# A change to a kernel

A Trainium2 kernel in Tile for eight cores. Each change is traced through the code before it is run; then its result is given, and at the end why.

## The inputs

From the reference program:

~~~python
kernel_name = 'mk_xattn_seq_d2_seqx_r4_e73dd4'
~~~

The reference program's inputs, by name, type and shape, before any split over the cores:

~~~text
x: bfloat16 [64, 128, 320]
ctx_768: bfloat16 [64, 128, 192]
L0_xattn_Wq: bfloat16 [320, 320]
L0_xattn_Wk: bfloat16 [192, 320]
L0_xattn_Wv: bfloat16 [192, 320]
L0_xattn_Wq_ca: bfloat16 [4, 320]
L0_xattn_Wk_ca: bfloat16 [192, 320]
L0_xattn_Wv_ca: bfloat16 [192, 320]
L0_xattn_Wout: bfloat16 [320, 320]
L0_xattn_b_out: bfloat16 [320]
L1_xattn_n1_g: bfloat16 [320]
L1_xattn_n1_b: bfloat16 [320]
L1_xattn_q1: bfloat16 [320, 320]
L1_xattn_k1: bfloat16 [320, 320]
L1_xattn_v1: bfloat16 [320, 320]
L1_xattn_o1_w: bfloat16 [320, 320]
L1_xattn_o1_b: bfloat16 [320]
L1_xattn_n2_g: bfloat16 [320]
L1_xattn_n2_b: bfloat16 [320]
L1_xattn_q2: bfloat16 [320, 320]
L1_xattn_k2: bfloat16 [192, 320]
L1_xattn_v2: bfloat16 [192, 320]
L1_xattn_o2_w: bfloat16 [320, 320]
L1_xattn_o2_b: bfloat16 [320]
L1_xattn_n3_g: bfloat16 [320]
L1_xattn_n3_b: bfloat16 [320]
L1_xattn_ff_w1: bfloat16 [320, 2560]
L1_xattn_ff_b1: bfloat16 [2560]
L1_xattn_ff_w2: bfloat16 [1280, 320]
L1_xattn_ff_b2: bfloat16 [320]
~~~

## The kernel

This version passes the check below.

~~~python
import concourse.bass as bass
import concourse.tile as tile
from concourse import mybir
from contextlib import ExitStack
F32 = mybir.dt.float32
BF = mybir.dt.bfloat16
AF = mybir.ActivationFunctionType
OP = mybir.AluOpType
AX = mybir.AxisListType
NB = 8
D = 320
DP = 384
C = 192
CP = 256
K3 = (0, 1, 2)
K2 = (0, 1)
SC0 = 40.0 ** -0.5
SC1 = 16.0 ** -0.5
RLO = 1e-30
RHI = 1e30
def input_shard_spec():
    ax = ("core_a", "core_b", "hbm")
    return {"x": (ax, None, None), "ctx_768": (ax, None, None)}
def kernel(tc: tile.TileContext, ins: dict, outs: list) -> None:
    nc = tc.nc
    out = outs[0]
    ins = {k: v[tuple(slice(None) for _ in v.shape)] for k, v in ins.items()}
    es = ExitStack()
    with es:
        cp = es.enter_context(tc.tile_pool(name="const", bufs=1))
        wp = es.enter_context(tc.tile_pool(name="work", bufs=2))
        att = ExitStack()
        ap_ = att.enter_context(tc.tile_pool(name="attc", bufs=1))
        ps = es.enter_context(tc.psum_pool(name="ps", bufs=1))
        def mm_ps(shape, dt=F32, name="mm"):
            return ps.tile(shape, dt, name=name, tag="mm", bufs=4)
        def ev(eng, o, i):
            if eng == "v":
                nc.vector.tensor_copy(out=o, in_=i)
            elif eng == "s":
                nc.scalar.copy(out=o, in_=i)
            else:
                nc.gpsimd.tensor_copy(out=o, in_=i)
        xg, cg = [], []
        for g in range(2):
            xg.append(ap_.tile([128, 4, DP], BF, name=f"x_in{g}"))
            cg.append(ap_.tile([128, 4, CP], BF, name=f"c_in{g}"))
        def load_act(g):
            nc.sync.dma_start(out=cg[g][:, :, 0:C], in_=ins["ctx_768"][4 * g : 4 * g + 4].rearrange("b s d -> s b d"))
            nc.scalar.dma_start(out=xg[g][:, :, 0:D], in_=ins["x"][4 * g : 4 * g + 4].rearrange("b s d -> s b d"))
        def alloc_w(name, rows, cols, pad=0, pool=None):
            return (pool or ap_).tile([128, (rows + 127) // 128, cols + pad], BF, name="w_" + name)
        def load_w(t, name, rows, cols, e0, e1):
            full = rows // 128
            src = ins[name]
            e0.dma_start(out=t[:, 0:full, 0:cols], in_=src[0 : full * 128, :].rearrange("(c p) n -> p c n", p=128))
            rem = rows - full * 128
            if rem:
                e1.dma_start(out=t[0:rem, full, 0:cols], in_=src[full * 128 : rows, :])
        wq = wp.tile([128, 3, DP], BF, name="w_wq", tag="bq")
        wk = wp.tile([128, 2, D], BF, name="w_wk", tag="bk")
        wv = alloc_w("wv", C, D)
        wqca = ap_.tile([4, DP], BF, name="wqca")
        wkca = alloc_w("wkca", C, D, 64)
        wvca = alloc_w("wvca", C, D, 64)
        wout = alloc_w("wout", D, D)
        q1 = alloc_w("q1", D, D, 64)
        k1 = alloc_w("k1", D, D, 64)
        v1 = alloc_w("v1", D, D)
        o1 = alloc_w("o1", D, D)
        q2 = alloc_w("q2", D, D, 64)
        k2 = alloc_w("k2", C, D, 64)
        v2 = alloc_w("v2", C, D)
        o2 = alloc_w("o2", D, D)
        w1 = alloc_w("w1", D, 2560, pool=cp)
        w2 = alloc_w("w2", 1280, D, pool=cp)
        vecs = cp.tile([6, DP], BF, name="vecs")
        b2bc = cp.tile([128, D], BF, name="b2bc")
        ident = cp.tile([128, 128], BF, name="ident")
        nc.gpsimd.memset(ident[:], 1.0)
        nc.gpsimd.affine_select(out=ident[:], in_=ident[:], pattern=[[-1, 128]], compare_op=OP.is_equal,
                                fill=0.0, base=0, channel_multiplier=1)
        nc.vector.memset(cg[0][:, :, C:CP], 0.0)
        nc.vector.memset(xg[0][:, :, D:DP], 0.0)
        nc.vector.memset(wk[64:128, 1, :], 0.0)
        nc.vector.memset(wq[64:128, 2, :], 0.0)
        nc.vector.memset(wqca[:, D:DP], 0.0)
        nc.vector.memset(cg[1][:, :, C:CP], 0.0)
        nc.vector.memset(xg[1][:, :, D:DP], 0.0)
        for t in (wv, wkca, wvca, k2, v2):
            nc.vector.memset(t[64:128, 1, :], 0.0)
        nc.vector.memset(wq[:, :, D:DP], 0.0)
        for t in (wkca, wvca):
            nc.vector.memset(t[:, :, D:DP], 0.0)
        for t in (wout, q1, k1, v1, o1, q2, o2, w1):
            nc.vector.memset(t[64:128, 2, :], 0.0)
        nc.vector.memset(vecs[:, D:DP], 0.0)
        load_act(0)
        load_w(wk, "L0_xattn_Wk", C, D, nc.sync, nc.sync)
        load_w(wq, "L0_xattn_Wq", D, D, nc.scalar, nc.scalar)
        nc.scalar.dma_start(out=wqca[:, 0:D], in_=ins["L0_xattn_Wq_ca"])
        load_w(wv, "L0_xattn_Wv", C, D, nc.sync, nc.sync)
        load_act(1)
        load_w(wkca, "L0_xattn_Wk_ca", C, D, nc.sync, nc.sync)
        load_w(wvca, "L0_xattn_Wv_ca", C, D, nc.sync, nc.sync)
        load_w(wout, "L0_xattn_Wout", D, D, nc.sync, nc.sync)
        load_w(q1, "L1_xattn_q1", D, D, nc.sync, nc.sync)
        load_w(k1, "L1_xattn_k1", D, D, nc.sync, nc.sync)
        load_w(v1, "L1_xattn_v1", D, D, nc.sync, nc.sync)
        load_w(o1, "L1_xattn_o1_w", D, D, nc.sync, nc.sync)
        load_w(k2, "L1_xattn_k2", C, D, nc.sync, nc.sync)
        load_w(v2, "L1_xattn_v2", C, D, nc.sync, nc.sync)
        load_w(q2, "L1_xattn_q2", D, D, nc.sync, nc.sync)
        load_w(o2, "L1_xattn_o2_w", D, D, nc.sync, nc.sync)
        load_w(w1, "L1_xattn_ff_w1", D, 2560, nc.sync, nc.sync)
        load_w(w2, "L1_xattn_ff_w2", 1280, D, nc.sync, nc.sync)
        def load_small():
            nc.gpsimd.dma_start(out=wout[64:65, 2, 0:D], in_=ins["L0_xattn_b_out"].unsqueeze(0))
            for i, n in enumerate(["n1_g", "n1_b", "n2_g", "n2_b", "n3_g", "n3_b"]):
                nc.gpsimd.dma_start(out=vecs[i : i + 1, 0:D], in_=ins["L1_xattn_" + n].unsqueeze(0))
            nc.gpsimd.dma_start(out=o1[64:65, 2, 0:D], in_=ins["L1_xattn_o1_b"].unsqueeze(0))
            nc.gpsimd.dma_start(out=o2[64:65, 2, 0:D], in_=ins["L1_xattn_o2_b"].unsqueeze(0))
            nc.gpsimd.dma_start(out=w1[64:65, 2, :], in_=ins["L1_xattn_ff_b1"].unsqueeze(0))
            nc.gpsimd.dma_start(out=b2bc[:], in_=ins["L1_xattn_ff_b2"].unsqueeze(0).to_broadcast([128, D]))
        neghalf = cp.tile([128, 4], F32, name="neghalf")
        nc.vector.memset(neghalf[:], -0.5)
        sel4 = ap_.tile([128, 4], BF, name="sel4")
        nc.gpsimd.memset(sel4[:], 1.0)
        nc.gpsimd.affine_select(out=sel4[:], in_=sel4[:], pattern=[[-1, 4]], compare_op=OP.is_equal,
                                fill=0.0, base=-124, channel_multiplier=1)
        rsel = ap_.tile([128, 4, 4, 8, 4], BF, name="rsel")
        nc.vector.memset(rsel[:], 0.0)
        for b in range(4):
            nc.vector.tensor_copy(out=rsel[:, b, b], in_=sel4[:].unsqueeze(1).to_broadcast([128, 8, 4]))
        hmask = ap_.tile([128, 8], F32, name="hmask")
        hm4 = ap_.tile([128, 8, 4], F32, name="hm4")
        nc.gpsimd.memset(hm4[:], 1.0)
        nc.gpsimd.affine_select(out=hm4[:], in_=hm4[:], pattern=[[-4, 8], [-32, 4]], compare_op=OP.is_ge,
                                fill=0.0, base=0, channel_multiplier=1)
        nc.gpsimd.affine_select(out=hm4[:], in_=hm4[:], pattern=[[4, 8], [32, 4]], compare_op=OP.is_ge,
                                fill=0.0, base=3, channel_multiplier=-1)
        nc.vector.tensor_reduce(out=hmask[:], in_=hm4[:], op=OP.add, axis=AX.X)
        hm = ap_.tile([128, 3, 8], F32, name="hm")
        nc.gpsimd.memset(hm[:], 1.0)
        nc.gpsimd.affine_select(out=hm[:], in_=hm[:], pattern=[[128, 3], [-40, 8]], compare_op=OP.is_ge,
                                fill=0.0, base=0, channel_multiplier=1)
        nc.gpsimd.affine_select(out=hm[:], in_=hm[:], pattern=[[-128, 3], [40, 8]], compare_op=OP.is_ge,
                                fill=0.0, base=39, channel_multiplier=-1)
        par4 = ap_.tile([128, 4], F32, name="par4")
        nc.gpsimd.memset(par4[:], 1.0)
        nc.gpsimd.affine_select(out=par4[:], in_=par4[:], pattern=[[-32, 4]], compare_op=OP.is_ge,
                                fill=0.0, base=0, channel_multiplier=1)
        nc.gpsimd.affine_select(out=par4[:], in_=par4[:], pattern=[[32, 4]], compare_op=OP.is_ge,
                                fill=0.0, base=15, channel_multiplier=-1)
        par = ap_.tile([128, 2], F32, name="par")
        nc.vector.tensor_reduce(out=par[:, 0:1], in_=par4[:], op=OP.add, axis=AX.X)
        nc.vector.tensor_scalar(out=par[:, 1:2], in0=par[:, 0:1], scalar1=-1.0, scalar2=1.0, op0=OP.mult, op1=OP.add)
        va0 = [ap_.tile([128, 4, 8, 41], BF, name=f"va0_{g}") for g in range(2)]
        xa = [ap_.tile([128, 4, 8, 41], BF, name=f"xa_{g}") for g in range(2)]
        va1 = [ap_.tile([128, 4, 20, 17], BF, name=f"va1_{g}") for g in range(2)]
        va2 = [ap_.tile([128, 4, 20, 17], BF, name=f"va2_{g}") for g in range(2)]
        vwm = [ap_.tile([128, 4, D], BF, name=f"vwm_{g}") for g in range(2)]
        gts = [ap_.tile([128, 128], BF, name=f"gt_{g}") for g in range(2)]
        abuf = [ap_.tile([128, 4, DP], BF, name=f"a_{g}") for g in range(2)]
        lnh = [cp.tile([128, 4, DP], BF, name=f"lnh_{g}") for g in range(2)]
        yb = [cp.tile([128, 4, D], F32, name=f"y_{g}") for g in range(2)]
        hTs = [cp.tile([128, 3, 512], BF, name=f"h3T{g}") for g in range(2)]
        rcs = cp.tile([128, 2, 4, 56], F32, name="rcs")
        ones = cp.tile([128, 128], BF, name="ones")
        nc.vector.memset(ones[:], 1.0)
        for g in range(2):
            nc.vector.memset(xa[g][:, :, :, 40:41], 1.0)
            nc.vector.memset(va0[g][:, :, :, 40:41], 1.0)
            nc.vector.memset(vwm[g][:], 0.0)
            for t in (abuf[g], lnh[g]):
                nc.vector.memset(t[:, :, D:DP], 0.0)
                nc.vector.memset(t[:, :, D : D + 1], 1.0)
            nc.vector.memset(va1[g][:, :, :, 16:17], 1.0)
            nc.vector.memset(va2[g][:, :, :, 16:17], 1.0)
        def t3():
            return wp.tile([128, 3, 512], BF, name="T", tag="T3", bufs=3)
        def tr_b(src, dst, b, n, eng):
            p = mm_ps([128, n, 128], BF)
            for c in range(n):
                nc.tensor.transpose(p[:, c, :], src[:, b, 128 * c : 128 * c + 128], ident[:])
            ev(eng, dst[:, :, 128 * b : 128 * b + 128], p[:])
        def proj_T(w, ks, lo, src):
            p = mm_ps([128, 512])
            for c in ks:
                nc.tensor.matmul(p[:], lhsT=w[:, c, lo : lo + 128], rhs=src[:, c, :], start=(c == 0), stop=(c == ks[-1]))
            return p
        def proj_v(w, ks, src, dst, nh, dh, b, eng):
            p = mm_ps([128, D])
            for c in ks:
                nc.tensor.matmul(p[:], lhsT=src[:, c, 128 * b : 128 * b + 128], rhs=w[:, c, 0:D],
                                 start=(c == 0), stop=(c == ks[-1]))
            ev(eng, dst[:, b, :, 0:dh], p[:].rearrange("p (h d) -> p h d", h=nh))
        def s_tile():
            return ps.tile([128, 512], F32, name="s", tag="s", bufs=4)
        exps = []
        def p_tile(long):
            return wp.tile([128, 512], BF, name="pT", tag="pM" if long else "pT", bufs=8 if long else 14)
        def exp_tile(s, nk, scale, long=False):
            t = p_tile(long)
            exps.append(nc.scalar.activation(out=t[0:nk, :], in_=s[0:nk, :], func=AF.Exp, scale=scale))
            return t
        def safe_tile(items, nk, scale, long=False):
            s = s_tile()
            for i, (q, k) in enumerate(items):
                nc.tensor.matmul(s[:, 128 * i : 128 * i + nk], lhsT=q, rhs=k, start=True, stop=True)
            sv = s[:].rearrange("p (i k) -> p i k", i=4)[:, :, 0:nk]
            mx = wp.tile([128, 4], F32, name="smx", tag="smx")
            nc.vector.tensor_reduce(out=mx[:], in_=sv, op=OP.max, axis=AX.X)
            d = wp.tile([128, 4, 128], F32, name="sd", tag="sd")
            nc.vector.tensor_tensor(out=d[:, :, 0:nk], in0=sv, in1=mx[:].unsqueeze(2).to_broadcast([128, 4, nk]),
                                    op=OP.subtract)
            e = wp.tile([128, 4, 128], BF, name="se", tag="se", bufs=1)
            nc.scalar.activation(out=e[:, :, 0:nk], in_=d[:, :, 0:nk], func=AF.Exp, scale=scale)
            p = mm_ps([128, 512], BF)
            for i in range(4):
                nc.tensor.transpose(p[0:nk, 128 * i : 128 * i + 128], e[:, i, 0:nk], ident[:])
            t = p_tile(long)
            nc.vector.tensor_copy(out=t[0:nk, :], in_=p[0:nk, :])
            return t
        def pv(slots, nk, va, b, nh, dh, dst, rc):
            o = ps.tile([128, nh, dh + 1], F32, name="pv", tag="mm", bufs=4)
            for h in range(nh):
                t, off = slots[(b, h)]
                nc.tensor.matmul(o[:, h, :], lhsT=t[0:nk, off : off + 128], rhs=va[0:nk, b, h, :], start=True, stop=True)
            nc.vector.reciprocal(out=rc, in_=o[:, :, dh])
            nc.vector.tensor_tensor(out=dst[:, b, 0:D].rearrange("p (h d) -> p h d", h=nh), in0=o[:, :, 0:dh],
                                    in1=rc.unsqueeze(2).to_broadcast([128, nh, dh]), op=OP.mult)
        def ln_b(g, b):
            y, h = yb[g][:, b, :], lnh[g]
            st = wp.tile([128, 6], F32, name="st", tag="st", bufs=8)
            mv = wp.tile([128, 2], F32, name="mv", tag="mv", bufs=8)
            rs = wp.tile([128, 1], F32, name="rs", tag="rs", bufs=8)
            nc.vector.bn_stats(out=st[:], in_=y)
            nc.vector.bn_aggr(out=mv[:], in_=st[:])
            ve = wp.tile([128, 1], F32, name="ve", tag="ve", bufs=8)
            nc.gpsimd.tensor_scalar(out=ve[:], in0=mv[:, 1:2], scalar1=1.0, scalar2=1e-5, op0=OP.mult, op1=OP.add)
            nc.gpsimd.tensor_tensor(out=rs[:], in0=ve[:], in1=neghalf[:, 0:1], op=OP.pow)
            nc.vector.tensor_scalar(out=h[:, b, 0:D], in0=y, scalar1=mv[:, 0:1], scalar2=rs[:, 0:1],
                                    op0=OP.subtract, op1=OP.mult)
        def ln3_tr(g, q):
            p = mm_ps([128, 3, 2, 128], BF)
            for e in range(2):
                for c in range(3):
                    nc.tensor.transpose(p[:, c, e, :], lnh[g][:, 2 * q + e, 128 * c : 128 * c + 128], ident[:])
            for c in range(3):
                dst = hTs[g][:, c, 256 * q : 256 * q + 256].rearrange("p (e s) -> p e s", e=2)
                if c == 1:
                    nc.vector.tensor_scalar(out=dst, in0=p[:, c], scalar1=gv[:, c, 4:5], scalar2=gv[:, c, 5:6],
                                            op0=OP.mult, op1=OP.add)
                else:
                    nc.scalar.activation(out=dst, in_=p[:, c], func=AF.Identity, scale=gv[:, c, 4:5], bias=gv[:, c, 5:6])
        def ln_tr(g, b):
            tr_b(lnh[g], hTs[g], b, 3, "s")
        def outproj_b(g, b, aT, w, resid, extra=None):
            p = mm_ps([128, D])
            for c in K3:
                nc.tensor.matmul(p[:], lhsT=aT[:, c, 128 * b : 128 * b + 128], rhs=w[:, c, 0:D],
                                 start=(c == 0), stop=(c == 2 and extra is None))
            if extra is not None:
                nc.tensor.matmul(p[:], lhsT=extra[0][:], rhs=extra[1][:, b, :], start=False, stop=True)
            nc.vector.tensor_tensor(out=yb[g][:, b, :], in0=p[:], in1=resid[:, b, 0:D], op=OP.add)
            ln_b(g, b)
        wqp = ap_.tile([128, 3, 8, 64], BF, name="wqp")
        wkp = ap_.tile([128, 2, 8, 64], BF, name="wkp")
        nc.gpsimd.memset(wkp[:, :, :, 40:64], 0.0)
        nc.gpsimd.memset(wqp[:, :, :, 40:64], 0.0)
        for c in K2:
            nc.vector.tensor_copy(out=wkp[:, c, :, 0:40], in_=wk[:, c, :].rearrange("p (h d) -> p h d", h=8))
        for c in K3:
            nc.vector.tensor_copy(out=wqp[:, c, :, 0:40], in_=wq[:, c, 0:D].rearrange("p (h d) -> p h d", h=8))
        wqpv = wqp[:].rearrange("p c h d -> p c (h d)")
        wkpv = wkp[:].rearrange("p c h d -> p c (h d)")
        wqcab = ap_.tile([128, 3, 4, 8, 4], BF, name="wqcab")
        wqT = ap_.tile([128, 3, DP], BF, name="wqT")
        def prep_l0():
            tp = mm_ps([128, 3, 4], BF)
            for c in K3:
                nc.tensor.transpose(tp[:, c, :], wqca[:, 128 * c : 128 * c + 128], ident[0:4, 0:4])
            for c in K3:
                nc.vector.tensor_tensor(out=wqcab[:, c],
                                        in0=tp[:, c, :].unsqueeze(1).unsqueeze(1).to_broadcast([128, 4, 8, 4]),
                                        in1=hm[:, c, :].unsqueeze(1).unsqueeze(3).to_broadcast([128, 4, 8, 4]), op=OP.mult)
            for c in K3:
                tp = mm_ps([128, DP], BF)
                for c2 in K3:
                    nc.tensor.transpose(tp[:, 128 * c2 : 128 * c2 + 128], wq[:, c2, 128 * c : 128 * c + 128], ident[:])
                ev("v", wqT[:, c, :], tp[:])
        gv = cp.tile([128, 3, 6], F32, name="gv")
        bcol = ap_.tile([128, 2, 3, 128], BF, name="bcol")
        def prep_vecs():
            nc.vector.memset(bcol[:], 0.0)
            tp = mm_ps([128, 3, 6], BF)
            for c in K3:
                nc.tensor.transpose(tp[:, c, :], vecs[:, 128 * c : 128 * c + 128], ident[0:6, 0:6])
            ev("v", gv[:], tp[:])
            nc.vector.memset(gv[64:65, 2, 4:5], 1.0)
            for i in range(2):
                ev("v", bcol[:, i, :, 64], tp[:, :, 2 * i + 1])
        def dup3(w, ks):
            for c in ks:
                nc.vector.tensor_copy(out=w[:, c, 320:384], in_=w[:, c, 256:320])
        def fold(w, li, n, bias=True, off=0):
            sl = slice(off, off + n)
            if bias:
                p = mm_ps([128, 512])
                for c in K3:
                    nc.tensor.matmul(p[:, 0:n], lhsT=bcol[:, li, c, :], rhs=w[:, c, sl], start=(c == 0),
                                     stop=(c == 2))
                ev("v", w[64:128, 2, sl], p[64:128, 0:n])
            for c in K3:
                r = 64 if c == 2 else 128
                nc.gpsimd.tensor_scalar(out=w[0:r, c, sl], in0=w[0:r, c, sl], scalar1=gv[0:r, c, 2 * li : 2 * li + 1],
                                        scalar2=0.0, op0=OP.mult, op1=OP.add)
        st0 = {}
        def l0_front(g, first=True):
            x, ct = xg[g], cg[g]
            ctxT = wp.tile([128, 2, 512], BF, name="ctxT", tag="T2")
            xT = t3()
            qT = wp.tile([128, 4, 512], BF, name="qT0", tag="bq")
            kT = wp.tile([128, 4, 512], BF, name="kT0", tag="bk")
            for b in range(4):
                tr_b(ct, ctxT, b, 2, "sv"[b % 2])
                tr_b(x, xT, b, 3, "vs"[b % 2])
                yield 0.6
            for b in range(4):
                nc.gpsimd.tensor_copy(out=xa[g][:, b, :, 0:40], in_=x[:, b, 0:D].rearrange("p (h d) -> p h d", h=8))
            casel = wp.tile([128, 4, 64, 2], BF, name="casel", tag="casel", bufs=1)
            nc.gpsimd.tensor_copy(out=casel[:], in_=ct[:, :, 0:C].rearrange("p b (k e) -> p b k e", e=3)[:, :, :, 0:2])
            nc.gpsimd.tensor_copy(out=casel[:, :, 63, 1:2], in_=ct[:, :, 191:192])
            if g == 0 and first:
                prep_l0()
                yield 1.0
            cap = mm_ps([128, 128])
            for b in range(4):
                nc.tensor.matmul(cap[:], lhsT=rsel[:, b].rearrange("p b h t -> p (b h t)"),
                                 rhs=casel[:, b].rearrange("p k e -> p (k e)"), start=(b == 0), stop=(b == 3))
            caexp = wp.tile([128, 8, 128], BF, name="caexp", tag="caexp")
            nc.vector.tensor_tensor(out=caexp[:], in0=cap[:].unsqueeze(1).to_broadcast([128, 8, 128]),
                                    in1=hmask[:].unsqueeze(2).to_broadcast([128, 8, 128]), op=OP.mult)
            gp = mm_ps([128, 512])
            for c in K3:
                nc.tensor.matmul(gp[:], lhsT=wqcab[:, c].rearrange("p b h t -> p (b h t)"), rhs=xT[:, c, :],
                                 start=(c == 0), stop=(c == 2))
            for b in range(4):
                ev("v", gts[g][32 * b : 32 * b + 32, :], gp[32 * b : 32 * b + 32, 128 * b : 128 * b + 128])
            yield 1.2
            for m in range(4):
                ev("v" if m % 2 else "s", kT[:, m, :], proj_T(wkpv, K2, 128 * m, ctxT)[:])
                ev("s" if m % 2 else "v", qT[:, m, :], proj_T(wqpv, K3, 128 * m, xT)[:])
                yield 1.4
            for b in range(4):
                proj_v(wv, K2, ctxT, va0[g], 8, 40, b, "vs"[b % 2])
                yield 0.35
            cax = ctxT[:].rearrange("p c (b s) -> p c b s", b=4)[:, :, :, 124:128]
            kb = wp.tile([128, 3, 4, 8, 4], BF, name="kb", tag="kb", bufs=1)
            vb = wp.tile([128, 3, 4, 8, 4], BF, name="vb", tag="vb", bufs=1)
            for w, dst in ((wkca, kb), (wvca, vb)):
                p = mm_ps([128, 3, 16])
                for m in K3:
                    for c in K2:
                        nc.tensor.matmul(p[:, m, :], lhsT=w[:, c, 128 * m : 128 * m + 128], rhs=cax[:, c],
                                         start=(c == 0), stop=(c == 1))
                for m in K3:
                    nc.vector.tensor_tensor(
                        out=dst[:, m],
                        in0=p[:, m, :].rearrange("p (b t) -> p b t", b=4).unsqueeze(2).to_broadcast([128, 4, 8, 4]),
                        in1=hm[:, m, :].unsqueeze(1).unsqueeze(3).to_broadcast([128, 4, 8, 4]), op=OP.mult)
                yield 0.4
            mp = mm_ps([128, 3, 128])
            for m in K3:
                for c in K3:
                    nc.tensor.matmul(mp[:, m, :], lhsT=wqT[:, c, 128 * m : 128 * m + 128],
                                     rhs=kb[:, c].rearrange("p b h t -> p (b h t)"), start=(c == 0), stop=(c == 2))
            msb = wp.tile([128, 3, 128], BF, name="msb", tag="msb")
            ev("v", msb[:], mp[:])
            vp = mm_ps([128, D])
            for c in K3:
                nc.tensor.matmul(vp[:], lhsT=vb[:, c].rearrange("p b h t -> p (b h t)"), rhs=wout[:, c, :],
                                 start=(c == 0), stop=(c == 2))
            for b in range(4):
                ev("v", vwm[g][32 * b : 32 * b + 32, b, :], vp[32 * b : 32 * b + 32, :])
            yield 1.0
            st0[g] = (ctxT, qT, kT, caexp, msb)
        def l0_attn(g, safe=False):
            _, qT, kT, caexp, msb = st0[g]
            a1, a0 = lnh[g], abuf[g]
            a1T, a0T = t3(), t3()
            ca, sl0 = {}, {}
            def ca_round(hh):
                sl = [] if safe else [s_tile() for _ in range(4)]
                for b, s in enumerate(sl):
                    nc.tensor.matmul(s[:], lhsT=gts[g][32 * b : 32 * b + 32, :],
                                     rhs=caexp[32 * b : 32 * b + 32, 4 * hh : 4 * hh + 4, :].rearrange("p h k -> p (h k)"),
                                     start=True, stop=True)
                for b in range(4):
                    if safe:
                        rows = slice(32 * b, 32 * b + 32)
                        t = safe_tile([(caexp[rows, 4 * hh + k, :], gts[g][rows, :]) for k in range(4)], 128, SC0)
                    else:
                        t = exp_tile(sl[b], 128, SC0)
                    for k in range(4):
                        ca[(b, 4 * hh + k)] = (t, 128 * k)
            def scores(b):
                if not safe:
                    sl = [s_tile(), s_tile()]
                    for k in range(4):
                        for j in range(2):
                            nc.tensor.matmul(sl[j][0:124, 128 * k : 128 * k + 128],
                                             lhsT=kT[64 * j : 64 * j + 64, k, 128 * b : 128 * b + 124],
                                             rhs=qT[64 * j : 64 * j + 64, k, 128 * b : 128 * b + 128], start=True, stop=True)
                for j in range(2):
                    if safe:
                        rows = slice(64 * j, 64 * j + 64)
                        t = safe_tile([(qT[rows, k, 128 * b : 128 * b + 128], kT[rows, k, 128 * b : 128 * b + 124])
                                       for k in range(4)], 124, SC0)
                    else:
                        t = exp_tile(sl[j], 124, SC0)
                    for k in range(4):
                        sl0[(b, 2 * k + j)] = (t, 128 * k)
            ca_round(0)
            yield 0.6
            ca_round(1)
            yield 0.6
            for i in range(11):
                if i < 4:
                    scores(i)
                if 1 <= i <= 4:
                    tr_b(a1, a1T, i - 1, 3, "s")
                yield 0.7
                if i < 4:
                    pv(ca, 128, xa[g], i, 8, 40, a1, rcs[:, g, i, 0:8])
                if 2 <= i <= 5:
                    tr_b(a0, a0T, i - 2, 3, "s")
                yield 0.6
                if 1 <= i <= 4:
                    pv(sl0, 124, va0[g], i - 1, 8, 40, a0, rcs[:, g, i - 1, 8:16])
                if i == 5:
                    s3 = mm_ps([128, 128])
                    for b in range(4):
                        for c in K3:
                            nc.tensor.matmul(s3[:, 32 * b : 32 * b + 32], lhsT=a1T[:, c, 128 * b : 128 * b + 128],
                                             rhs=msb[:, c, 32 * b : 32 * b + 32], start=(c == 0), stop=(c == 2))
                    mx = wp.tile([128, 32], F32, name="mx3", tag="mx3")
                    s3v = s3[:].rearrange("p (n t) -> p n t", t=4)
                    nc.vector.tensor_reduce(out=mx[:], in_=s3v, op=OP.max, axis=AX.X)
                    e3 = wp.tile([128, 32, 4], F32, name="e3", tag="e3")
                    nc.vector.tensor_tensor(out=e3[:], in0=s3v, in1=mx[:].unsqueeze(2).to_broadcast([128, 32, 4]),
                                            op=OP.subtract)
                    nc.scalar.activation(out=e3[:], in_=e3[:], func=AF.Exp, scale=SC0)
                    sm = wp.tile([128, 32], F32, name="sm3", tag="sm3")
                    nc.vector.tensor_reduce(out=sm[:], in_=e3[:], op=OP.add, axis=AX.X)
                    nc.vector.reciprocal(out=sm[:], in_=sm[:])
                    p3 = wp.tile([128, 128], BF, name="p3", tag="p3")
                    nc.vector.tensor_tensor(out=p3[:].rearrange("p (n t) -> p n t", t=4), in0=e3[:],
                                            in1=sm[:].unsqueeze(2).to_broadcast([128, 32, 4]), op=OP.mult)
                if i == 6:
                    tp3 = mm_ps([128, 128], BF)
                    nc.tensor.transpose(tp3[:], p3[:], ident[:])
                    p3T = wp.tile([128, 128], BF, name="p3T", tag="p3T")
                    ev("v", p3T[:], tp3[:])
                if 6 <= i <= 9:
                    outproj_b(g, i - 6, a0T, wout, xg[g], extra=(p3T, vwm[g]))
                if 7 <= i <= 10:
                    ln_tr(g, i - 7)
                yield 0.6
        def l1_attn(g, wq_, wk_, wv_, wo_, ctx, va, ro, safe=False):
            hT = hTs[g]
            kin, ks = (st0[g][0], K2) if ctx else (hT, K3)
            qm = wp.tile([128, 2, 3, 4, 128], BF, name="qm", tag="bq")
            kt = wp.tile([128, 3, 512], BF, name="kt", tag="bk")
            def qproj(m):
                p = proj_T(wq_, K3, 128 * m, hT)
                pv4 = p[:].rearrange("p (b s) -> p b s", b=4)
                nc.scalar.mul(out=qm[:, 0, m], in_=pv4, mul=par[:, 0:1])
                nc.vector.tensor_scalar(out=qm[:, 1, m], in0=pv4, scalar1=par[:, 1:2], scalar2=None, op0=OP.mult)
            def kproj(m):
                ev("s", kt[:, m, :], proj_T(wk_, ks, 128 * m, kin)[:])
            def vproj(b):
                proj_v(wv_, ks, kin, va, 20, 16, b, "vs"[b % 2])
            if ctx:
                for m in (2, 0, 1):
                    kproj(m)
                    yield 0.6
                for b in range(4):
                    vproj(b)
                    yield 0.4
                for m in (2, 0, 1):
                    qproj(m)
                    yield 0.8
            else:
                for m in (2, 0, 1):
                    qproj(m)
                    yield 0.8
                    kproj(m)
                    yield 0.8
                for b in range(4):
                    vproj(b)
                    yield 0.5
            slots = {}
            def round_(items, long=False):
                sl = [] if safe else [s_tile() for _ in range(4)]
                for i in range(0 if safe else 2):
                    for j in range(4):
                        b, m = items[j][i]
                        nc.tensor.matmul(sl[j][:, 256 * i : 256 * i + 256],
                                         lhsT=kt[32 * j : 32 * j + 32, m, 128 * b : 128 * b + 128],
                                         rhs=qm[32 * j : 32 * j + 32, :, m, b, :],
                                         start=True, stop=True)
                for j in range(4):
                    if safe:
                        rows = slice(32 * j, 32 * j + 32)
                        t = safe_tile([(qm[rows, e, m, b, :], kt[rows, m, 128 * b : 128 * b + 128])
                                       for b, m in items[j] for e in range(2)], 128, SC1, long)
                    else:
                        t = exp_tile(sl[j], 128, SC1, long)
                    for i in range(2):
                        b, m = items[j][i]
                        hb = 8 * m + 2 * (j if m < 2 else j % 2)
                        slots[(b, hb)] = (t, 256 * i)
                        slots[(b, hb + 1)] = (t, 256 * i + 128)
            round_([[(0, 2), (1, 2)], [(0, 2), (1, 2)], [(2, 2), (3, 2)], [(2, 2), (3, 2)]], long=True)
            yield 1.0
            a = abuf[g]
            aT = t3()
            for i in range(7):
                if i < 4:
                    round_([[(i, 0), (i, 1)] for _ in range(4)])
                if 2 <= i <= 5:
                    tr_b(a, aT, i - 2, 3, "v")
                yield 0.8
                if 1 <= i <= 4:
                    pv(slots, 128, va, i - 1, 20, 16, a, rcs[:, g, i - 1, ro : ro + 20])
                yield 0.6
                if 2 <= i <= 5:
                    outproj_b(g, i - 2, aT, wo_, yb[g])
                if ctx:
                    if i in (4, 6):
                        ln3_tr(g, i // 2 - 2)
                elif 3 <= i <= 6:
                    ln_tr(g, i - 3)
                yield 0.9
        def chain(g, safe=False):
            yield from l0_front(g, first=not safe)
            yield from l0_attn(g, safe)
            yield from l1_attn(g, q1, k1, v1, o1, False, va1[g], 16, safe)
            yield from l1_attn(g, q2, k2, v2, o2, True, va2[g], 36, safe)
        def prep1():
            load_small()
            prep_vecs()
            yield 1.0
            dup3(k1, K3)
            dup3(q1, K3)
            for w in (q1, v1):
                fold(w, 0, w.shape[2])
                yield 1.0
            fold(k1, 0, DP, bias=False)
            yield 1.0
        def prep2():
            dup3(q2, K3)
            dup3(k2, K2)
            fold(q2, 1, DP)
            yield 1.0
        def weave(gens):
            live = [list(x) for x in gens]
            while live:
                cur = min(live, key=lambda x: x[0])
                try:
                    cur[0] += next(cur[1])
                except StopIteration:
                    live.remove(cur)
        weave([(0.0, chain(0)), (8.0, chain(1)), (9.0, prep1()), (14.0, prep2())])
        def ff_tiles():
            return [wp.tile([128, 512], BF, name="ff", tag="ff", bufs=10) for _ in range(10)]
        def ff1(g, lo, hi, f, after=()):
            hT, n = hTs[g], hi - lo
            for m in range(10):
                pg = s_tile()
                for c in K3:
                    nc.tensor.matmul(pg[:, 0:n], lhsT=w1[:, c, 1280 + 128 * m : 1408 + 128 * m], rhs=hT[:, c, lo:hi],
                                     start=(c == 0), stop=(c == 2))
                gl = wp.tile([128, 512], F32, name="gl", tag="sd")
                act = nc.scalar.activation(out=gl[:, 0:n], in_=pg[:, 0:n], func=AF.Gelu)
                for e in after:
                    tc.add_manual_dep(act.ins, e.ins.name,
                                      mybir.DependencyInfo(mybir.DependencyClass.NoSync, mybir.DependencyReason.DATA),
                                      reason="one activation table after the other")
                pa = s_tile()
                for c in K3:
                    nc.tensor.matmul(pa[:, 0:n], lhsT=w1[:, c, 128 * m : 128 * m + 128], rhs=hT[:, c, lo:hi],
                                     start=(c == 0), stop=(c == 2))
                nc.vector.tensor_tensor(out=f[m][:, lo:hi], in0=pa[:, 0:n], in1=gl[:, 0:n], op=OP.mult)
        f0 = ff_tiles()
        ff1(0, 0, 512, f0, after=exps[-8:])
        cnt = cp.tile([128, 2], F32, name="cnt")
        cntb = cp.tile([128, 2], BF, name="cntb")
        tot = ps.tile([128, 1], F32, name="tot", tag="mm", bufs=4)
        for g in range(2):
            r = rcs[:, g].rearrange("p b h -> p (b h)")
            ok = wp.tile([128, 224], F32, name="ok", tag="ok", bufs=1)
            nc.vector.tensor_scalar(out=ok[:], in0=r, scalar1=RLO, scalar2=None, op0=OP.is_ge)
            nc.vector.scalar_tensor_tensor(out=ok[:], in0=r, scalar=RHI, in1=ok[:], op0=OP.is_le, op1=OP.mult)
            nc.vector.tensor_reduce(out=cnt[:, g : g + 1], in_=ok[:], op=OP.add, axis=AX.X)
            nc.vector.tensor_copy(out=cntb[:, g : g + 1], in_=cnt[:, g : g + 1])
            nc.tensor.matmul(tot[:], lhsT=ones[:], rhs=cntb[:, g : g + 1], start=(g == 0), stop=(g == 1))
        badi = cp.tile([1, 1], mybir.dt.int32, name="badi")
        nc.vector.tensor_scalar(out=badi[:], in0=tot[0:1, :], scalar1=128.0 * 448.0, scalar2=None, op0=OP.is_lt)
        bad = nc.values_load(badi[0:1, 0:1], min_val=0, max_val=1)
        with tc.If(bad > 0, preferred_fallthrough_block=False):
            for g in range(2):
                for _ in chain(g, safe=True):
                    pass
            ff1(0, 0, 512, f0)
        att.close()
        fp = es.enter_context(tc.tile_pool(name="ffp", bufs=1))
        res = fp.tile([128, NB, D], BF, name="res")
        pieces = [(0, 2), (2, 4), (4, 6), (6, 7), (7, 8)]
        every = [fp.tile([128, 8, hi - lo, D], BF, name=f"every{lo}") for lo, hi in pieces]
        outv = out[:, :, :].rearrange("(r b) s d -> b s r d", b=NB)
        for g in range(2):
            for b in range(4):
                nc.gpsimd.tensor_tensor(out=yb[g][:, b, :], in0=yb[g][:, b, :], in1=b2bc[:], op=OP.add)
        with tc.collective(replica_groups=[list(range(8))], shared_outs=[e[:] for e in every], sems=len(pieces)) as cc:
            def ff2(i, f):
                g, b = divmod(i, 4)
                p = mm_ps([128, D])
                for m in range(10):
                    nc.tensor.matmul(p[:], lhsT=f[m][:, 128 * b : 128 * b + 128], rhs=w2[:, m, :],
                                     start=(m == 0), stop=(m == 9))
                nc.vector.tensor_tensor(out=res[:, i, :], in0=p[:], in1=yb[g][:, b, :], op=OP.add)
                for k, (lo, hi) in enumerate(pieces):
                    if i == hi - 1:
                        inc = cc.remote_dma_broadcast_einops(
                            every[k][:].rearrange("p r b d -> p r (b d)"),
                            res[:, lo:hi, :].rearrange("p b d -> p (b d)"),
                            remote_sem=cc.sems[k], repeat="R p f -> S p R f")
                        cc.wait_inc(cc.sems[k], inc, acquire=[every[k][:]])
                        for j in range(lo, hi):
                            nc.sync.dma_start(out=outv[j], in_=every[k][:, :, j - lo, :])
            for b in range(4):
                ff2(b, f0)
            f1 = ff_tiles()
            for q in range(2):
                ff1(1, 256 * q, 256 * q + 256, f1)
                for b in range(2):
                    ff2(4 + 2 * q + b, f1)
~~~

## The check

Each version is built for the chip and then run in the instruction-level simulator with its race detector on. The run must end, and the outputs must be finite and agree with the reference within bounds. A version can fail by a data race, a semaphore race, a deadlock, NaN or inf, wrong values, a read of memory that it has not written, or a refusal by the build. The simulator fills memory that was never written with NaN and refuses most reads of bytes that still belong to an earlier tile. Tile gives a tile its slot at its first write; tiles of one tag take their slots in the order in which the code first writes them, while other ready work may be reordered; a deadlock over slots is found when the kernel is built.

## Change 1, to the kernel above

~~~diff
--- before.py
+++ after.py
@@ -196,37 +196,38 @@
                                  start=(c == 0), stop=(c == ks[-1]))
             ev(eng, dst[:, b, :, 0:dh], p[:].rearrange("p (h d) -> p h d", h=nh))
         def s_tile():
-            return ps.tile([128, 512], F32, name="s", tag="s", bufs=4)
+            return ps.tile([128, 4, 512], F32, name="s", tag="s", bufs=1)
         exps = []
         def p_tile(long):
-            return wp.tile([128, 512], BF, name="pT", tag="pM" if long else "pT", bufs=8 if long else 14)
+            return wp.tile([128, 4, 512], BF, name="pT", tag="pM" if long else "pT", bufs=2 if long else 3)
         def exp_tile(s, nk, scale, long=False):
             t = p_tile(long)
-            exps.append(nc.scalar.activation(out=t[0:nk, :], in_=s[0:nk, :], func=AF.Exp, scale=scale))
+            exps.append(nc.scalar.activation(out=t[0:nk], in_=s[0:nk], func=AF.Exp, scale=scale))
             return t
-        def safe_tile(items, nk, scale, long=False):
-            s = s_tile()
-            for i, (q, k) in enumerate(items):
-                nc.tensor.matmul(s[:, 128 * i : 128 * i + nk], lhsT=q, rhs=k, start=True, stop=True)
-            sv = s[:].rearrange("p (i k) -> p i k", i=4)[:, :, 0:nk]
-            mx = wp.tile([128, 4], F32, name="smx", tag="smx")
-            nc.vector.tensor_reduce(out=mx[:], in_=sv, op=OP.max, axis=AX.X)
-            d = wp.tile([128, 4, 128], F32, name="sd", tag="sd")
-            nc.vector.tensor_tensor(out=d[:, :, 0:nk], in0=sv, in1=mx[:].unsqueeze(2).to_broadcast([128, 4, nk]),
-                                    op=OP.subtract)
-            e = wp.tile([128, 4, 128], BF, name="se", tag="se", bufs=1)
-            nc.scalar.activation(out=e[:, :, 0:nk], in_=d[:, :, 0:nk], func=AF.Exp, scale=scale)
-            p = mm_ps([128, 512], BF)
-            for i in range(4):
-                nc.tensor.transpose(p[0:nk, 128 * i : 128 * i + 128], e[:, i, 0:nk], ident[:])
+        def safe_tile(groups, nk, scale, long=False):
             t = p_tile(long)
-            nc.vector.tensor_copy(out=t[0:nk, :], in_=p[0:nk, :])
+            for j, items in enumerate(groups):
+                s = s_tile()[:, 0, :]
+                for i, (q, k) in enumerate(items):
+                    nc.tensor.matmul(s[:, 128 * i : 128 * i + nk], lhsT=q, rhs=k, start=True, stop=True)
+                sv = s.rearrange("p (i k) -> p i k", i=4)[:, :, 0:nk]
+                mx = wp.tile([128, 4], F32, name="smx", tag="smx")
+                nc.vector.tensor_reduce(out=mx[:], in_=sv, op=OP.max, axis=AX.X)
+                d = wp.tile([128, 4, 128], F32, name="sd", tag="sd")
+                nc.vector.tensor_tensor(out=d[:, :, 0:nk], in0=sv, in1=mx[:].unsqueeze(2).to_broadcast([128, 4, nk]),
+                                        op=OP.subtract)
+                e = wp.tile([128, 4, 128], BF, name="se", tag="se", bufs=1)
+                nc.scalar.activation(out=e[:, :, 0:nk], in_=d[:, :, 0:nk], func=AF.Exp, scale=scale)
+                p = ps.tile([128, 4, 512], BF, name="sT", tag="s", bufs=1)[:, 0, :]
+                for i in range(4):
+                    nc.tensor.transpose(p[0:nk, 128 * i : 128 * i + 128], e[:, i, 0:nk], ident[:])
+                nc.vector.tensor_copy(out=t[0:nk, j, :], in_=p[0:nk, :])
             return t
         def pv(slots, nk, va, b, nh, dh, dst, rc):
             o = ps.tile([128, nh, dh + 1], F32, name="pv", tag="mm", bufs=4)
             for h in range(nh):
-                t, off = slots[(b, h)]
-                nc.tensor.matmul(o[:, h, :], lhsT=t[0:nk, off : off + 128], rhs=va[0:nk, b, h, :], start=True, stop=True)
+                t, j, off = slots[(b, h)]
+                nc.tensor.matmul(o[:, h, :], lhsT=t[0:nk, j, off : off + 128], rhs=va[0:nk, b, h, :], start=True, stop=True)
             nc.vector.reciprocal(out=rc, in_=o[:, :, dh])
             nc.vector.tensor_tensor(out=dst[:, b, 0:D].rearrange("p (h d) -> p h d", h=nh), in0=o[:, :, 0:dh],
                                     in1=rc.unsqueeze(2).to_broadcast([128, nh, dh]), op=OP.mult)
@@ -392,43 +393,47 @@
             a1T, a0T = t3(), t3()
             ca, sl0 = {}, {}
             def ca_round(hh):
-                sl = [] if safe else [s_tile() for _ in range(4)]
-                for b, s in enumerate(sl):
-                    nc.tensor.matmul(s[:], lhsT=gts[g][32 * b : 32 * b + 32, :],
-                                     rhs=caexp[32 * b : 32 * b + 32, 4 * hh : 4 * hh + 4, :].rearrange("p h k -> p (h k)"),
-                                     start=True, stop=True)
+                rows = [slice(32 * b, 32 * b + 32) for b in range(4)]
+                if safe:
+                    t = safe_tile([[(caexp[r, 4 * hh + k, :], gts[g][r, :]) for k in range(4)] for r in rows], 128, SC0)
+                else:
+                    s = s_tile()
+                    for b, r in enumerate(rows):
+                        nc.tensor.matmul(s[:, b, :], lhsT=gts[g][r, :],
+                                         rhs=caexp[r, 4 * hh : 4 * hh + 4, :].rearrange("p h k -> p (h k)"),
+                                         start=True, stop=True)
+                    t = exp_tile(s, 128, SC0)
                 for b in range(4):
-                    if safe:
-                        rows = slice(32 * b, 32 * b + 32)
-                        t = safe_tile([(caexp[rows, 4 * hh + k, :], gts[g][rows, :]) for k in range(4)], 128, SC0)
-                    else:
-                        t = exp_tile(sl[b], 128, SC0)
                     for k in range(4):
-                        ca[(b, 4 * hh + k)] = (t, 128 * k)
-            def scores(b):
-                if not safe:
-                    sl = [s_tile(), s_tile()]
-                    for k in range(4):
-                        for j in range(2):
-                            nc.tensor.matmul(sl[j][0:124, 128 * k : 128 * k + 128],
-                                             lhsT=kT[64 * j : 64 * j + 64, k, 128 * b : 128 * b + 124],
-                                             rhs=qT[64 * j : 64 * j + 64, k, 128 * b : 128 * b + 128], start=True, stop=True)
-                for j in range(2):
-                    if safe:
-                        rows = slice(64 * j, 64 * j + 64)
-                        t = safe_tile([(qT[rows, k, 128 * b : 128 * b + 128], kT[rows, k, 128 * b : 128 * b + 124])
-                                       for k in range(4)], 124, SC0)
-                    else:
-                        t = exp_tile(sl[j], 124, SC0)
-                    for k in range(4):
-                        sl0[(b, 2 * k + j)] = (t, 128 * k)
+                        ca[(b, 4 * hh + k)] = (t, b, 128 * k)
+            def scores(q):
+                def op(e, j, k):
+                    cols = slice(128 * (2 * q + e), 128 * (2 * q + e) + 128)
+                    keys = slice(128 * (2 * q + e), 128 * (2 * q + e) + 124)
+                    rows = slice(64 * j, 64 * j + 64)
+                    return qT[rows, k, cols], kT[rows, k, keys]
+                if safe:
+                    t = safe_tile([[op(e, j, k) for k in range(4)] for e in range(2) for j in range(2)], 124, SC0)
+                else:
+                    s = s_tile()
+                    for e in range(2):
+                        for k in range(4):
+                            for j in range(2):
+                                qq, kk = op(e, j, k)
+                                nc.tensor.matmul(s[0:124, 2 * e + j, 128 * k : 128 * k + 128], lhsT=kk, rhs=qq,
+                                                 start=True, stop=True)
+                    t = exp_tile(s, 124, SC0)
+                for e in range(2):
+                    for j in range(2):
+                        for k in range(4):
+                            sl0[(2 * q + e, 2 * k + j)] = (t, 2 * e + j, 128 * k)
             ca_round(0)
             yield 0.6
             ca_round(1)
             yield 0.6
             for i in range(11):
-                if i < 4:
-                    scores(i)
+                if i in (0, 2):
+                    scores(i // 2)
                 if 1 <= i <= 4:
                     tr_b(a1, a1T, i - 1, 3, "s")
                 yield 0.7
@@ -503,26 +508,24 @@
                     yield 0.5
             slots = {}
             def round_(items, long=False):
-                sl = [] if safe else [s_tile() for _ in range(4)]
-                for i in range(0 if safe else 2):
-                    for j in range(4):
-                        b, m = items[j][i]
-                        nc.tensor.matmul(sl[j][:, 256 * i : 256 * i + 256],
-                                         lhsT=kt[32 * j : 32 * j + 32, m, 128 * b : 128 * b + 128],
-                                         rhs=qm[32 * j : 32 * j + 32, :, m, b, :],
-                                         start=True, stop=True)
+                if safe:
+                    t = safe_tile([[(qm[32 * j : 32 * j + 32, e, m, b, :], kt[32 * j : 32 * j + 32, m, 128 * b : 128 * b + 128])
+                                    for b, m in items[j] for e in range(2)] for j in range(4)], 128, SC1, long)
+                else:
+                    s = s_tile()
+                    for i in range(2):
+                        for j in range(4):
+                            b, m = items[j][i]
+                            nc.tensor.matmul(s[:, j, 256 * i : 256 * i + 256],
+                                             lhsT=kt[32 * j : 32 * j + 32, m, 128 * b : 128 * b + 128],
+                                             rhs=qm[32 * j : 32 * j + 32, :, m, b, :], start=True, stop=True)
+                    t = exp_tile(s, 128, SC1, long)
                 for j in range(4):
-                    if safe:
-                        rows = slice(32 * j, 32 * j + 32)
-                        t = safe_tile([(qm[rows, e, m, b, :], kt[rows, m, 128 * b : 128 * b + 128])
-                                       for b, m in items[j] for e in range(2)], 128, SC1, long)
-                    else:
-                        t = exp_tile(sl[j], 128, SC1, long)
                     for i in range(2):
                         b, m = items[j][i]
                         hb = 8 * m + 2 * (j if m < 2 else j % 2)
-                        slots[(b, hb)] = (t, 256 * i)
-                        slots[(b, hb + 1)] = (t, 256 * i + 128)
+                        slots[(b, hb)] = (t, j, 256 * i)
+                        slots[(b, hb + 1)] = (t, j, 256 * i + 128)
             round_([[(0, 2), (1, 2)], [(0, 2), (1, 2)], [(2, 2), (3, 2)], [(2, 2), (3, 2)]], long=True)
             yield 1.0
             a = abuf[g]
@@ -579,7 +582,7 @@
         def ff1(g, lo, hi, f, after=()):
             hT, n = hTs[g], hi - lo
             for m in range(10):
-                pg = s_tile()
+                pg = mm_ps([128, 512])
                 for c in K3:
                     nc.tensor.matmul(pg[:, 0:n], lhsT=w1[:, c, 1280 + 128 * m : 1408 + 128 * m], rhs=hT[:, c, lo:hi],
                                      start=(c == 0), stop=(c == 2))
@@ -589,13 +592,13 @@
                     tc.add_manual_dep(act.ins, e.ins.name,
                                       mybir.DependencyInfo(mybir.DependencyClass.NoSync, mybir.DependencyReason.DATA),
                                       reason="one activation table after the other")
-                pa = s_tile()
+                pa = mm_ps([128, 512])
                 for c in K3:
                     nc.tensor.matmul(pa[:, 0:n], lhsT=w1[:, c, 128 * m : 128 * m + 128], rhs=hT[:, c, lo:hi],
                                      start=(c == 0), stop=(c == 2))
                 nc.vector.tensor_tensor(out=f[m][:, lo:hi], in0=pa[:, 0:n], in1=gl[:, 0:n], op=OP.mult)
         f0 = ff_tiles()
-        ff1(0, 0, 512, f0, after=exps[-8:])
+        ff1(0, 0, 512, f0, after=exps[-3:])
         cnt = cp.tile([128, 2], F32, name="cnt")
         cntb = cp.tile([128, 2], BF, name="cntb")
         tot = ps.tile([128, 1], F32, name="tot", tag="mm", bufs=4)
~~~

### Trace

1. The diff, in order.
 - `s_tile`: PSUM tag "s" goes from 4 tiles of [128, 512] F32 to one of [128, 4, 512].
 - `p_tile`: pT goes from 14 x 1 KiB to 3 x 4 KiB, pM from 8 x 1 KiB to 2 x 4 KiB.
 - `exp_tile`: one ACT instruction over `s[0:nk]`, 2048 columns.
 - `safe_tile`: takes four groups; `s` is bank 0 of an s tile; the transposes go to a BF tile "sT", also tag "s".
 - `pv`: slots become (t, j, off).
 - `ca_round`, `scores`, `round_`: one tile per round; `scores(q)` covers b = 2q, 2q+1 and is called at i = 0 and 2.
 - `ff1`: `pg` and `pa` move to tag "mm".
 - `after=exps[-3:]`.

2. PSUM and SBUF space. mm has 4 slots of at most 2 KiB (512 F32), so 4 banks. "s" is 1 x 8 KiB, 4 banks. Total 8 of 8. "sT" is 4 x 512 x 2 B = 4 KiB, under the tag maximum. In SBUF pT + pM falls from 22 to 20 KiB per partition. Space closes.

3. Is an ACT read across four banks legal? `s[0:nk]` is [nk, 4, 512], contiguous in a partition. The Trainium skill's advanced-details page says trn2 may read multiple PSUM banks with one instruction, and its ScalarE page gives a 4K free-dimension limit for PSUM; 2048 is inside it. Output is BF in SBUF. Legal.

4. Does each exp read only written bytes?
 - `ca_round`: `s[:, b, :]` for b = 0..3, 128 x 512 each: all covered.
 - `scores`: `s[0:124, 2 * e + j, 128 * k : 128 * k + 128]`; e, j give banks 0..3 and k the four column blocks; the exp reads rows 0:124 only.
 - `round_`: `s[:, j, 256 * i : 256 * i + 256]`, rhs [32, 2, 128], so 256 columns; j, i cover all.
 No unwritten byte is read; `pv` reads `t[0:nk, ...]` with nk = 124 for sl0.

5. Can different row tiles of the PE now hit one bank at once? The PSUM page warns of two row tiles in one bank x quadrant. In `ca_round`, row strip 32b writes bank b. In `round_`, strip 32j writes bank j. In `scores`, strip 64j writes bank 2e+j, so banks 0 and 2 belong to j = 0, banks 1 and 3 to j = 1. No bank sees two row tiles. Each matmul is start and stop alone, so clearing bits harms no open sum. In `safe_tile`, group j uses bank 0, but group j+1's `s` needs the slot back from `p`, whose reader is the VectorE copy, so it is ordered. No collision.

6. Indices. ca: head 4hh+k of b is bank b, offset 128k. sl0: head 2k+j of b = 2q+e is bank 2e+j, offset 128k; operands are `qT[rows, k, cols]`, `kT[rows, k, keys]` with 124 keys, as before. `round_`: (j, 256i) and +128 for the second parity. Safe groups: scores enumerates e then j, index 2e+j; round enumerates (b, m) then e, offset 256i+128e. In every case lhsT is q in the safe form and k in the fast form. Values agree.

7. Is sl0 ready for its reader? At i = 1, `pv(sl0, ..., i - 1)` uses b = 0, from `scores(0)` at i = 0. At i = 2, b = 1, same tile. At i = 3, b = 2, from `scores(1)` at i = 2. At i = 4, b = 3. Every key exists.

8. Do three pT slots deadlock? Chain 0: `ca_round(0)`, `ca_round(1)`, `scores(0)` take all three. `scores(1)`, written at i = 2, is the fourth. The ca tiles now serve all b and live until `pv(ca)` at i = 3. The first sl0 tile is last read by `pv(sl0, b=1)` at i = 2, after `scores(1)` in the code. So the exp of `scores(1)` waits for later code. Does that later code need the exp? Between them come `tr_b(a1, 1)`, `pv(ca, 2)`, `tr_b(a0, 0)`, all on mm, using ca or b = 0 results only. None needs `scores(1)` or tag "s". Ready work may go ahead, so the slot is freed. No cycle.

9. The weave. Chain 0's front costs 2.4+1+1.2+5.6+1.4+0.8+1 = 13.4, so its i loop starts at 14.6, with 1.9 per trip. Chain 1's front costs 12.4 from 8.0, so its `ca_round(0)` comes at 20.4, when pT holds chain 0's two ca tiles and second sl0 tile. It waits for `pv(ca, 3)` at 21.0, which needs mm only; both ca slots then go to chain 1. Chain 1 `scores(0)` at 21.6 waits for chain 0's `pv(sl0, 3)` at 23.5; mm writes before it are `pv(sl0, 2)`, two `tr_b`, chain 1's `pv(ca, 0)`, none needing the pending tile. Chain 1 `scores(1)` at about 25.4 repeats step 8. A pending exp also keeps the only s slot, but no releasing `pv` uses "s". No cycle here.

10. L1. Chain 0 rounds come at 43.3, 45.6, 47.9, 50.2, each tile read one trip later, so two live. Chain 1's first is at about 50.3, a third; its second at 52.6 follows chain 0's `pv(2)` at 51.0. pM: one tile per running attention, released at `pv` i = 4 before that chain's next long round; two suffice.

11. The safe path under `tc.If`. `p` takes the slot of `s`: s is last read by the subtract, and the transposes need `e`, which follows it, so s is released first. `t` is first written by the copy for j = 0 and kept for j = 1..3; those groups need tags s, smx, sd, se, none held by t. At i = 2, `scores(1)` again waits for `pv(sl0, 1)` later in the same block. This needs reordering inside the block, which holds if ready work is taken there as outside; instructions there may not mix with outside ones, and the releasing ones are inside. Strict code order inside would be a deadlock; nothing printed says so.

12. `ff1` on mm. `pg` is released by Gelu, `pa` by the multiply. The Gelus wait for the last three exps (chain 1's final rounds 1..3, on ACT); mm tiles of both chains precede `pg` in code, so no wait points back. Then `tot` follows, and ff2's `p` follows its f writers. f1's slots wait for `ff2(3)`, whose `p` precedes `pg` of f1. `gl` keeps tag "sd" with 2 slots. Closes.

13. Weighing. No space, legality, coverage, bank or index fault appears. The riskiest new access is the fourth pT tile, written by `scores(1)` while three are held; `pv(sl0, 124, va0[g], i - 1, ...)` at i = 2 closes it, as it needs nothing from `scores(1)`. The same wait inside the If is the remaining doubt. The forecast is a pass, with a slot deadlock as the alternative.

Verdict before the run: it passes the check (chance of passing: 77 in 100).

### Result

The version passed the check.

## Why change 1 passed

A near version deadlocked:

~~~text
concourse.bass_interp.DeadlockException: Deadlock detected!
Tile pT_2981 (needed by I-2998, InstTensorCopy from kernel.py::224) is waiting for a slot of tag 'pT' (without tag= or offset=, a tile's tag is its name) of pool 'work' (bufs=3); all of that tag's slots are held by pT_2736, pT_2805, pT_2874.
Tile mm_3050 (needed by I-3051, InstMatmult from kernel.py::185) is waiting for a slot of tag 'mm' (without tag= or offset=, a tile's tag is its name) of pool 'ps' (bufs=4); all of that tag's slots are held by mm_2993, mm_3010, mm_3027, mm_3044.
If the tiles on a line above must be live at the same time, raise bufs= for their tag or give some of them another tag.
[cut]
~~~

From that version to this one:

~~~diff
--- before.py
+++ after.py
@@ -208,8 +208,8 @@
             t = p_tile(long)
             for j, items in enumerate(groups):
-                s = mm_ps([128, 512])
+                s = s_tile()[:, 0, :]
                 for i, (q, k) in enumerate(items):
                     nc.tensor.matmul(s[:, 128 * i : 128 * i + nk], lhsT=q, rhs=k, start=True, stop=True)
-                sv = s[:].rearrange("p (i k) -> p i k", i=4)[:, :, 0:nk]
+                sv = s.rearrange("p (i k) -> p i k", i=4)[:, :, 0:nk]
                 mx = wp.tile([128, 4], F32, name="smx", tag="smx")
                 nc.vector.tensor_reduce(out=mx[:], in_=sv, op=OP.max, axis=AX.X)
@@ -219,5 +219,5 @@
                 e = wp.tile([128, 4, 128], BF, name="se", tag="se", bufs=1)
                 nc.scalar.activation(out=e[:, :, 0:nk], in_=d[:, :, 0:nk], func=AF.Exp, scale=scale)
-                p = mm_ps([128, 512], BF)
+                p = ps.tile([128, 4, 512], BF, name="sT", tag="s", bufs=1)[:, 0, :]
                 for i in range(4):
                     nc.tensor.transpose(p[0:nk, 128 * i : 128 * i + 128], e[:, i, 0:nk], ident[:])
~~~

The narrow place is the safe path. With `bufs=3` for tag "pT", the two `ca_round` tiles and the `scores(0)` tile hold every slot, so the tile that `scores(1)` writes at i = 2 must wait for a `pv` written later in the code. Its first write is `nc.vector.tensor_copy(out=t[0:nk, j, :], in_=p[0:nk, :])`, and its source `p` stays occupied until that copy runs.

The rule, from the message and the stated slot rule: a waiting tile is harmless only if whatever frees its slot needs no tag whose slots the waiter and what is queued behind it keep all occupied, and tiles of one tag take slots in code order.

Here `s_tile()[:, 0, :]` and the "sT" tile put that scratch on tag "s". The releasing `pv` and the `tr_b` calls before it take PSUM from tag "mm" alone, so they proceed and free pT.

The near version took both from `mm_ps`. Its message shows the closed loop: `pT_2981`, needed by an InstTensorCopy, waits for pT, while a matmul's `mm_3050` waits with all four mm slots held. The held mm tiles are numbered 17 apart, as one `safe_tile` group of that version has five tiles and twelve instructions, and the stuck copy comes five after mm_2993: they are the `p` tiles of the four groups, held behind that copy. The tile six after mm_3044, mm_3050, is that of the `tr_b` written after `scores(1)`; it is shut out, and with it the `pv` that would free pT. The fast path used `s_tile()` in both versions.

On a chip. No chip run of this version is shown, and a pass in the simulator leaves that open.

The trace in hindsight. The forecast was right. Step 11 covers the critical path: the `scores(1)` wait inside `tc.If`. It correctly says the releasing `pv` is written later in the same block. It checked `t` against "tags s, smx, sd, se", which is accurate, but did not name the mm/s split as the protection there; step 8's "all on mm" states it for the fast path, and step 13's closing line rests on it.

Step 11 left open whether ready work is reordered inside the block; the passing build settles that for this case.

Step 9's statement that a pending exp "also keeps the only s slot, but no releasing `pv` uses "s"" is the deciding fact in general form. Recounted sums (8 banks, 13.4, 14.6, 12.4, 22 to 20 KiB) hold.

To carry over. When merging tiles leaves a tag with fewer slots than the code order needs, so that a write waits for a later reader, check that the waiter's scratch is not on the tag that this reader must allocate from, on the fallback path too.
